# A change to a kernel

A Trainium2 kernel in raw Bass. Each change is traced through the code before it is run; then its result is given, and at the end why.

## The inputs

From the reference program:

~~~python
kernel_name = 'mk_vit_tower_postln_d1_tok_img768_r4_76e0e3'
~~~

The reference program's inputs, by name, type and shape:

~~~text
x: float32 [64, 3, 112, 112]
L0_tok_W: float32 [192, 768]
L0_attn_w_attn: float32 [192, 576]
L0_attn_b_attn: float32 [576]
L0_attn_w_proj: float32 [192, 192]
L0_attn_b_proj: float32 [192]
L0_attn_rel_emb: float32 [511, 16]
L0_ffn_Wg: float32 [8, 192]
L0_ffn_bg: float32 [8]
L0_ffn_Wqkv: float32 [576, 192]
L0_ffn_bqkv: float32 [576]
L0_ffn_Wproj: float32 [192, 192]
L0_ffn_bproj: float32 [192]
L0_ffn_A: float32 [8, 16, 192]
L0_ffn_ba: float32 [8, 16]
L0_ffn_Bm: float32 [8, 576, 16]
L0_ffn_bb: float32 [8, 576]
~~~

## The kernel

This version passes the check below. Parts that the changes do not touch are left out, as marked.

~~~python
from contextlib import ExitStack
import concourse.bass as bass
from concourse import mybir
F32 = mybir.dt.float32
BF16 = mybir.dt.bfloat16
U32 = mybir.dt.uint32
ALU = mybir.AluOpType
ACT = mybir.ActivationFunctionType
AX = mybir.AxisListType
def build(nc, x, tok_w, w_attn, b_attn, w_proj, b_proj, rel_emb, wg, bg, wqkv, bqkv, wproj2, bproj2,
          lora_a, lora_ba, lora_b, lora_bb, out):
    NB, CH, HI, WI = x.shape
    E, PD = tok_w.shape
    PATCH = 16
    HP, WP = HI // PATCH, WI // PATCH
    S = HP * WP
    SEQ = 2
    T = SEQ * S
    TILES = NB // SEQ
    GB = 16
    GROUPS = NB // GB
    GT = GB // SEQ
    GP = HP * GB
    H = 12
# ... lines 25 to 30 stand in the diff
    QKV = 3 * E
    PB = 64
    PP = PB + S
    PAIRS = H // 2
    SCALE = float(D) ** -0.5
# ... lines 36 to 42 stand in the diff
        def sem(name):
            return ctx.enter_context(nc.semaphore(name))
# ... lines 45 to 73 stand in the diff
        lora = sb("lora", [C + 1, 2, ER + NE])
        xb = sb("xb", [GP, CH, PATCH * WI])
        xr = sb("xr", [GP, CH * WP, PATCH * PATCH])
        xt = sb("xt", [128, KX, GB * S])
        hstage = [sb(f"hstage{u}", [T, E]) for u in range(2)]
        h_all = sb("h_all", [T, TILES * E])
        ht_all = sb("ht_all", [C, TILES * 2 * T])
        class Layer:
# ... lines 82 to 90 stand in the diff
                self.sum = sb(f"sum{n}", [PP, H])
                self.rsum = sb(f"rsum{n}", [PP, H])
                self.pt = sb(f"pt{n}", [PP, PAIRS, PP])
                self.yt = sb(f"yt{n}", [C + 1, 2, T])
                self.res = sb(f"res{n}", [T, E])
                self.st = sb(f"st{n}", [T, 6])
                self.pad = sb(f"pad{n}", [1, 1])
                self.mv = sb(f"mv{n}", [T, 2])
                self.lnv = sb(f"lnv{n}", [T, 1])
                self.rstd = sb(f"rstd{n}", [T, 1])
                self.ht_ready = sem(f"ht_ready{n}")
                self.qk_done = sem(f"qk_done{n}")
                self.v_done = sem(f"v_done{n}")
                self.q_ready = sem(f"q_ready{n}")
                self.k_ready = sem(f"k_ready{n}")
                self.kbd_ready = sem(f"kbd_ready{n}")
                self.v_ready = sem(f"v_ready{n}")
                self.scores_done = [sem(f"scores_done{n}_{c}") for c in range(2)]
                self.mx_ready = [sem(f"mx_ready{n}_{c}") for c in range(2)]
                self.sub_ready = [sem(f"sub_ready{n}_{c}") for c in range(2)]
                self.exp_ready = [sem(f"exp_ready{n}_{c}") for c in range(2)]
                self.sum_ready = sem(f"sum_ready{n}")
                self.rsum_ready = sem(f"rsum_ready{n}")
# ... lines 114 to 125 left out
        L1 = Layer(1, 0)
        L2 = Layer(2, 4)
        L2.q_ready = L2.k_ready
        h1s = sb("h1s", [T, E])
        o_sb = sb("o_sb", [T, E])
        hwt = sb("hwt", [ER, 128])
        nmax = sb("nmax", [PP, 1])
        ex = sb("ex", [PP, NE])
        esum = sb("esum", [PP, 1])
        resum = sb("resum", [PP, 1])
        top8 = sb("top8", [PP, 8])
        idx8 = sb("idx8", [PP, 8], U32)
        en = sb("en", [PP, NE])
        pick0 = sb("pick0", [PP, NE])
        pick1 = sb("pick1", [PP, NE])
        comb = sb("comb", [PP, 1 + NE])
        hw = sb("hw", [PP, ER])
        tokw_loaded = sem("tokw_loaded")
        weights_loaded = sem("weights_loaded")
        x_loaded = sem("x_loaded")
        ident_ready = sem("ident_ready")
        rel_zeroed = sem("rel_zeroed")
        pool_step = sem("pool_step")
        consts_ready = sem("consts_ready")
        dve_consts = sem("dve_consts")
        prep_tr = sem("prep_tr")
        prep_act = sem("prep_act")
        prep_dve = sem("prep_dve")
        prep_extra = sem("prep_extra")
        xr_ready = sem("xr_ready")
        xtr_done = sem("xtr_done")
        xt_act = sem("xt_act")
        xt_dve = sem("xt_dve")
        emb_done = sem("emb_done")
        hstage_ready = sem("hstage_ready")
        htr_done = sem("htr_done")
        htall_ready = sem("htall_ready")
        hall_ready = sem("hall_ready")
        tr2_done = sem("tr2_done")
        lora_done = sem("lora_done")
        nmax_ready = sem("nmax_ready")
        ex_ready = sem("ex_ready")
        router_step = sem("router_step")
        hw_ready = sem("hw_ready")
        hwtr_done = sem("hwtr_done")
# ... lines 171 to 177 stand in the diff
                prep.append(([(tokw_raw[:, half, (k + j) * 128:(k + j + 1) * 128], j * C) for j in range(3)],
                             128, 3 * C, tokw[:, k:k + 3, half * C:(half + 1) * C], 1.0))
        TOK_PREP = len(prep)
        for kc in range(2):
            for m in range(0, 6, 3):
                prep.append(([(wqkv_raw[:, m + j, kc * C:(kc + 1) * C], j * C) for j in range(3)],
                             C, 3 * C, w2[0:C, kc, m * C:(m + 3) * C], 1.0))
        for m in range(0, 6, 3):
            prep.append(([(bm_raw[:, m + j, :, :].rearrange("p e r -> p (e r)"), j * C) for j in range(3)],
                         ER, 3 * C, b2[:, m * C:(m + 3) * C], LORA_SCALE))
        for kc in range(2):
            prep.append(([(wproj_raw[:, j, kc * C:(kc + 1) * C], j * C) for j in range(2)],
# ... lines 190 to 197 stand in the diff
        def run(eng, iteration):
            for i in range(STAGES):
                iteration(i, lambda s, i=i: i >= s)
            with eng.Fori(STAGES, TILES) as i:
                iteration(i, lambda s: True)
            for i in range(TILES, TILES + STAGES - 1):
                iteration(i, lambda s, i=i: i - s < TILES)
        def at(eng, semaphore, n):
            if not (isinstance(n, int) and n <= 0):
                eng.wait_ge(semaphore, n)
        block = ctx.enter_context(nc.Block())
        @block.sync
        def _(sp):
            def load_x(g):
                src = x[g * GB:(g + 1) * GB].rearrange("b c (h q) w -> h b c (q w)", q=PATCH)
                for hp in range(HP):
                    sp.dma_start(xb[hp * GB:(hp + 1) * GB], src[hp]).then_inc(x_loaded, 16)
            sp.dma_start(tokw_raw[:], tok_w.rearrange("(h p) k -> p h k", p=C)).then_inc(tokw_loaded, 16)
# ... lines 216 to 239 stand in the diff
            out_rows = out.rearrange("b n e -> (b n) e")
            with sp.Fori(0, TILES) as t:
                sp.wait_ge(L2.ln_ready, t + 1)
                sp.dma_start(out_rows[bass.ds(t * T, T)], o_sb[:]).then_inc(out_stored, 16)
            sp.wait_ge(out_stored, 16 * TILES)
        @block.gpsimd
        def _(pool):
            steps = [0]
            def step(ins):
                steps[0] += 1
# ... lines 250 to 274 stand in the diff
            step(nc.gpsimd.memset(hwt[:], 0.0))
            step(nc.gpsimd.memset(L2.ht[C:C + 1 + NE], 1.0))
            nc.gpsimd.memset(comb[:], 1.0).then_inc(consts_ready, 1)
            with pool.Fori(0, GROUPS) as g:
                for k in range(GT):
                    pool.wait_ge(hstage_ready, g * GT + (k + 1))
                    nc.gpsimd.tensor_copy(h_all[:, bass.ds(g * (GT * E) + k * E, E)],
                                          hstage[k % 2][:]).then_inc(hall_ready, 1)
            def take_input(t):
                if not (isinstance(t, int) and t == 0):
                    pool.wait_ge(L1.v_done, t)
                nc.gpsimd.tensor_copy(
                    L1.ht[0:C].rearrange("p c (s q) -> p c s q", s=2)[:, :, :, 0:S],
                    ht_all[:, bass.ds(t * (2 * T), 2 * T)].rearrange("p (c s j) -> p c s j", c=2, s=SEQ),
                ).then_inc(L1.ht_ready, 1)
            def block_diagonal(L, t):
# ... lines 291 to 302 stand in the diff
            def iteration(i, live):
                if live(0):
                    take_input(i)
                if live(3):
                    block_diagonal(L2, i - 3)
                if live(0):
                    block_diagonal(L1, i)
                if live(1):
                    keep_h1(i - 1)
            pool.wait_ge(htall_ready, TILES)
            pool.wait_ge(prep_tr, N_PREP)
            run(pool, iteration)
        @block.tensor
        def _(pe):
            def transpose_weights(first, last_one):
                for n in range(first, last_one):
                    parts, rows, cols, dst, scale = prep[n]
                    if n >= first + 8:
                        pe.wait_ge(prep_act if n % 2 == 0 else prep_dve, (n - 8) // 2 + 1)
                    for src, col in parts:
                        k = src.shape[0]
                        last = nc.tensor.transpose(
                            ps[0:rows, n % 8, col:col + (cols if len(parts) == 1 else k)], src, ident[0:k, 0:k])
# ... lines 326 to 331 left out
            def htranspose(g, k):
# ... lines 333 to 335 left out
                for c in range(2):
                    last = nc.tensor.transpose(ps[0:C, 6 + k % 2, c * T:(c + 1) * T],
                                               hstage[k % 2][:, c * C:(c + 1) * C], ident[0:T, 0:T])
                last.then_inc(htr_done, 1)
            with pe.Fori(0, GROUPS) as g:
                pe.wait_ge(xr_ready, g * CH + CH)
                for n in range(XE):
                    w, half = n // 2, n % 2
                    if n >= 4:
                        pe.wait_ge(xt_act if n % 2 == 0 else xt_dve, g * WP + ((n - 4) // 2 + 1))
                    for j in range(3):
                        k = half * 3 + j
                        last = nc.tensor.transpose(ps[:, n % 4, j * GP:(j + 1) * GP],
                                                   xr[:, (k // 2) * WP + w, (k % 2) * 128:(k % 2) * 128 + 128],
                                                   ident[0:GP, 0:GP])
                    last.then_inc(xtr_done, 1)
                pe.wait_ge(xt_act, g * WP + WP)
                pe.wait_ge(xt_dve, g * WP + WP)
                for k in range(GT):
                    if k >= 2:
                        pe.wait_ge(hstage_ready, g * GT + (k - 1))
                    for kx in range(KX):
                        last = nc.tensor.matmul(ps[0:T, 4 + k % 2, 0:E], xt[:, kx, k * T:(k + 1) * T],
                                                tokw[:, kx, :], start=(kx == 0), stop=(kx == KX - 1))
                    last.then_inc(emb_done, 1)
                    if k >= 1:
                        htranspose(g, k - 1)
                htranspose(g, GT - 1)
                pe.wait_ge(htall_ready, g * GT + GT)
# ... lines 365 to 406 stand in the diff
                for n, (k, src) in enumerate(chunks):
                    last = nc.tensor.matmul(ps[0:PP, L.bm, 0:E], src[:, 0:PP], w_of(n)[0:k, 2 * E:3 * E],
                                            start=(n == 0), stop=(n == len(chunks) - 1))
                last.then_inc(L.v_done, 1)
            def transpose_probs(L, t):
                pf = L.p[:].rearrange("p h j -> p (h j)")
                for c in range(2):
                    at(pe, L.p_ready[c], t + 1)
                    for g in range(3):
                        k = (3 * c + g) * 128
                        last = nc.tensor.transpose(ps[0:PP, L.bs + c, g * PP:(g + 1) * PP], pf[:, k:k + PP],
                                                   ident[0:PP, 0:PP])
                    last.then_inc(L.ptr_done[c], 1)
            def weigh_values(L, t):
                at(pe, L.v_ready, t + 1)
                for c in range(2):
                    at(pe, L.pt_ready[c], t + 1)
                    for g in range(3):
                        for s in range(SEQ):
                            last = nc.tensor.matmul(
                                ps[32 * g:32 * g + 32, L.bs + c, s * S:(s + 1) * S],
                                L.vbd[0:PP, s, 32 * (3 * c + g):32 * (3 * c + g) + 32],
                                L.pt[:, 3 * c + g, s * PB:s * PB + S], start=True, stop=True)
                    last.then_inc(L.pv_done[c], 1)
            def out_project(L, w, t):
                at(pe, L.yt_ready, t + 1)
                for c, k in ((0, C + 1), (1, C)):
                    last = nc.tensor.matmul(ps[0:T, L.bs, 0:E], L.yt[0:k, c, :], w[0:k, c, :],
                                            start=(c == 0), stop=(c == 1))
                last.then_inc(L.proj_done, 1)
            def transpose_h1(t):
                at(pe, L1.ln_ready, t + 1)
                if not (isinstance(t, int) and t + 2 > TILES):
                    at(pe, L1.v_ready, t + 2)
                for c in range(2):
                    last = nc.tensor.transpose(ps[0:C, L1.bm, c * T:(c + 1) * T], h1s[:, c * C:(c + 1) * C],
                                               ident[0:T, 0:T])
                last.then_inc(tr2_done, 1)
            def route(t):
                at(pe, L2.ht_ready, t + 1)
                at(pe, L2.v_ready, t)
                for c, k in ((0, C + 1), (1, C)):
                    last = nc.tensor.matmul(ps[0:PP, L2.bm, 0:ER + NE], L2.ht[0:k, c, 0:PP],
                                            lora[0:k, c, :], start=(c == 0), stop=(c == 1))
                last.then_inc(lora_done, 1)
            def transpose_hw(t):
                at(pe, hw_ready, t + 1)
                nc.tensor.transpose(ps[0:1 + NE, L2.bm, 128:128 + PP], comb[:], ident[0:PP, 0:PP])
                nc.tensor.transpose(ps[0:ER, L2.bm, 0:PP], hw[:], ident[0:PP, 0:PP]).then_inc(hwtr_done, 1)
            def tokens_of(buffer):
                return buffer.rearrange("p (s q) -> p s q", s=2)[:, :, 0:S]
            chunks1 = [(C, L1.ht[0:C, 0, :]), (C, L1.ht[0:C, 1, :])]
            chunks2 = [(C + 1 + NE, L2.ht[:, 0, :]), (C, L2.ht[0:C, 1, :]), (ER, hwt[:, :])]
# ... lines 460 to 466 stand in the diff
                    scores(L1, b)
                if live(4):
                    transpose_probs(L2, e)
                if live(2):
                    transpose_h1(c)
                if live(0):
                    project_qk(L1, [(C, ht_all[:, bass.ds(a * (2 * T) + n * T, T)]) for n in range(2)], w_of1, a)
                if live(4):
                    weigh_values(L2, e)
                if live(0):
                    at(pe, L1.ht_ready, a + 1)
                    at(pe, L2.ht_ready, a - 1)
                    project_v(L1, chunks1, w_of1, a)
                if live(4):
                    out_project(L2, p2, e)
                if live(2):
                    route(c)
                if live(1):
                    transpose_probs(L1, b)
                if live(3):
                    scores(L2, d, (0,))
                if live(1):
# ... lines 489 to 493 left out
                if live(2):
                    transpose_hw(c)
                    project_qk2(c)
                    project_v(L2, chunks2, w_of2, c)
# ... lines 498 to 500 left out
        def _(act):
            nc.scalar.preload_act_table_set("natural_log_exp_and_others")
            def copy_weights(first, last_one):
                for n in range(first, last_one):
                    parts, rows, cols, dst, scale = prep[n]
                    if n % 2 == 0:
                        act.wait_ge(prep_tr, n + 1)
                        src = ps[0:rows, n % 8, 0:cols]
                        if len(dst.shape) == 3:
                            src = src.rearrange("p (a b) -> p a b", a=dst.shape[1])
                        nc.scalar.activation(dst, src, ACT.Copy, scale=scale).then_inc(prep_act, 1)
            copy_weights(0, TOK_PREP)
            with act.Fori(0, GROUPS) as g:
                for w in range(WP):
                    act.wait_ge(xtr_done, g * XE + (2 * w + 1))
                    for j in range(3):
                        last = nc.scalar.copy(
                            xt_view[:, j, :, :, w],
                            ps[:, (2 * w) % 4, j * GP:(j + 1) * GP].rearrange("p (h b) -> p h b", h=HP))
                    last.then_inc(xt_act, 1)
                for k in range(GT):
                    act.wait_ge(emb_done, g * GT + (k + 1))
                    if k >= 2:
                        act.wait_ge(htr_done, g * GT + (k - 1))
                        act.wait_ge(hall_ready, g * GT + (k - 1))
                    nc.scalar.copy(hstage[k % 2][:], ps[0:T, 4 + k % 2, 0:E]).then_inc(hstage_ready, 1)
                act.wait_ge(htr_done, g * GT + GT)
                act.wait_ge(hall_ready, g * GT + GT)
            copy_weights(TOK_PREP, N_PREP)
# ... lines 530 to 550 stand in the diff
                src = ps[:, L.bm, 0:E].rearrange("p (g e d) -> p g e d", g=PAIRS, e=2)
                for s in range(SEQ):
                    dst = L.vbd[:, s, :].rearrange("p (g e d) -> p g e d", g=PAIRS, e=2)
                    for e in range(2):
                        last = nc.scalar.copy(dst[e * PB:e * PB + S, :, e, :], src[s * PB:s * PB + S, :, e, :])
                last.then_inc(L.v_ready, 1)
            def take_pt(L, t):
                for c in range(2):
                    at(act, L.ptr_done[c], t + 1)
                    nc.scalar.copy(L.pt[:, 3 * c:3 * c + 3, :].rearrange("p g i -> p (g i)"),
                                   ps[0:PP, L.bs + c, 0:3 * PP]).then_inc(L.pt_ready[c], 1)
            def take_y(L, t):
                at(act, L.proj_done, t)
                for c in range(2):
# ... lines 565 to 571 stand in the diff
            def take_h1(t):
                at(act, tr2_done, t + 1)
                at(act, L2.v_done, t)
                nc.scalar.copy(L2.ht[0:C].rearrange("p c (s q) -> p c s q", s=2)[:, :, :, 0:S],
                               ps[0:C, L1.bm, 0:2 * T].rearrange("p (c s j) -> p c s j", c=2, s=SEQ)
                               ).then_inc(L2.ht_ready, 1)
            def router_exp(t):
                at(act, nmax_ready, t + 1)
                nc.scalar.activation(ex[:], ps[0:PP, L2.bm, ER:ER + NE], ACT.Exp, bias=nmax[:, 0:1],
                                     accum_out=esum[:, 0:1]).then_inc(ex_ready, 1)
            def take_hw(t):
                at(act, hwtr_done, t + 1)
                nc.scalar.copy(L2.ht[C:C + 1 + NE, 0, 0:PP], ps[0:1 + NE, L2.bm, 128:128 + PP])
                nc.scalar.copy(hwt[:, 0:PP], ps[0:ER, L2.bm, 0:PP]).then_inc(hwt_ready, 1)
            def inverse_deviation(L, t):
                at(act, L.mv_ready, t + 1)
                at(act, L.ln_ready, t)
                nc.scalar.activation(L.lnv[:], L.mv[:, 1:2], ACT.Ln, bias=eps_col[:, 0:1]).then_inc(L.lnv_ready, 1)
                at(act, L.lnv_ready, t + 1)
                nc.scalar.activation(L.rstd[:], L.lnv[:], ACT.Exp, scale=-0.5).then_inc(L.rstd_ready, 1)
            act.wait_ge(prep_extra, 1)
            def iteration(i, live):
# ... lines 594 to 629 left out
        def _(dve):
            def copy_weights(first, last_one):
                for n in range(first, last_one):
                    parts, rows, cols, dst, scale = prep[n]
                    if n % 2 == 1:
                        dve.wait_ge(prep_tr, n + 1)
                        src = ps[0:rows, n % 8, 0:cols]
                        if len(dst.shape) == 3:
                            src = src.rearrange("p (a b) -> p a b", a=dst.shape[1])
                        if scale == 1.0:
                            last = nc.vector.tensor_copy(dst, src)
                        else:
                            last = nc.vector.tensor_scalar(dst, src, scale, None, ALU.mult)
# ... lines 643 to 649 left out
            def take_pixels(g):
                for w in range(WP):
                    dve.wait_ge(xtr_done, g * XE + (2 * w + 2))
                    for j in range(3):
                        last = nc.vector.tensor_copy(
                            xt_view[:, 3 + j, :, :, w],
                            ps[:, (2 * w + 1) % 4, j * GP:(j + 1) * GP].rearrange("p (h b) -> p h b", h=HP))
                    last.then_inc(xt_dve, 1)
            def take_ht(g):
                for k in range(GT):
                    dve.wait_ge(htr_done, g * GT + (k + 1))
                    nc.vector.tensor_copy(ht_all[:, bass.ds(g * (GT * 2 * T) + k * 2 * T, 2 * T)],
                                          ps[0:C, 6 + k % 2, 0:2 * T]).then_inc(htall_ready, 1)
            copy_weights(0, TOK_PREP)
            regroup(16 * HP)
            with dve.Fori(0, GROUPS - 1) as g:
                take_pixels(g)
                regroup(g * (16 * HP) + 2 * 16 * HP)
                take_ht(g)
            take_pixels(GROUPS - 1)
            take_ht(GROUPS - 1)
            copy_weights(TOK_PREP, N_PREP)
            dve.wait_ge(consts_ready, 1)
# ... lines 673 to 721 stand in the diff
                    at(dve, h1_kept, t + 1)
                nc.vector.tensor_tensor(L.res[:], ps[0:T, L.bs, 0:E], h_all[:, bass.ds(t * E, E)],
                                        ALU.add).then_inc(L.res_ready, 1)
            def ln_stats(L, t):
                at(dve, L.res_ready, t + 1)
                nc.vector.bn_stats(L.st[:], L.res[:]).then_inc(L.st_ready, 1)
            def ln_aggregate(L, t):
                at(dve, L.st_ready, t + 1)
                nc.vector.memset(L.pad[:], 0.0)
                nc.vector.bn_aggr(L.mv[:], L.st[:]).then_inc(L.mv_ready, 1)
            def ln_apply(L, t):
                at(dve, L.rstd_ready, t + 1)
                if L is L1:
                    at(dve, tr2_done, t)
                    at(dve, h1_kept, t)
                    nc.vector.tensor_scalar(h1s[:], L.res[:], L.mv[:, 0:1], L.rstd[:, 0:1], ALU.subtract,
                                            ALU.mult).then_inc(L.ln_ready, 1)
                else:
                    at(dve, out_stored, t * 16)
                    nc.vector.tensor_scalar(o_sb[:], L.res[:], L.mv[:, 0:1], L.rstd[:, 0:1], ALU.subtract,
                                            ALU.mult).then_inc(L.ln_ready, 1)
            def router_max(t):
                at(dve, lora_done, t + 1)
                nc.vector.tensor_reduce(nmax[:], ps[0:PP, L2.bm, ER:ER + NE], AX.X, ALU.max,
                                        negate=True).then_inc(nmax_ready, 1)
            RS = 4
            def combine(t):
                def step(ins, k):
                    ins.then_inc(router_step, 1)
                    at(dve, router_step, t * RS + k)
                at(dve, ex_ready, t + 1)
                nc.vector.reciprocal(resum[:], esum[:])
                step(nc.vector.max(top8[:], ex[:]), 1)
                nc.vector.tensor_scalar(en[:], ex[:], resum[:, 0:1], None, ALU.mult)
                step(nc.vector.max_index(idx8[:], top8[:], ex[:]), 2)
                nc.vector.scalar_tensor_tensor(out=pick0[:], in0=iota8[:], scalar=idx8[:, 0:1], in1=en[:],
                                               op0=ALU.is_equal, op1=ALU.mult)
                step(nc.vector.scalar_tensor_tensor(out=pick1[:], in0=iota8[:], scalar=idx8[:, 1:2], in1=en[:],
                                                    op0=ALU.is_equal, op1=ALU.mult), 3)
                step(nc.vector.tensor_tensor(comb[:, 1:1 + NE], pick0[:], pick1[:], ALU.add), 4)
                nc.vector.tensor_tensor(
                    hw[:].rearrange("p (e r) -> p e r", e=NE),
                    ps[0:PP, L2.bm, 0:ER].rearrange("p (e r) -> p e r", e=NE),
                    comb[:, 1:1 + NE][:, :, None].to_broadcast([PP, NE, R]), ALU.mult).then_inc(hw_ready, 1)
# ... lines 766 to 817 left out
_OUT = ((64, 49, 192), 'float32')
def kernel(**inputs):
# ... lines 820 to 825 left out
    for name in _INS:
        a = _np.ascontiguousarray(inputs[name])
        arrays[f"in_{name}"] = a
        args.append(nc.dram_tensor(f"in_{name}", a.shape, _mybir.dt.from_np(a.dtype), kind="ExternalInput").ap())
    args.append(nc.dram_tensor("out_0", _OUT[0], _mybir.dt.from_np(_np.dtype(_OUT[1])), kind="ExternalOutput").ap())
# ... lines 831 to 833 left out
~~~

## The check

Each version is built for the chip and then run in the instruction-level simulator with its race detector on. The run must end, and the outputs must be finite and agree with the reference within bounds. A version can fail by a data race, a semaphore race, a deadlock, NaN or inf, wrong values, a read of memory that it has not written, or a refusal by the build. The simulator fills memory that was never written with NaN and refuses most reads of bytes that still belong to an earlier tile.

## Change 1, to the kernel above

~~~diff
--- before.py
+++ after.py
@@ -25,6 +25,11 @@
     D = E // H
     C = E // 2
     HC = H // 2
+    F = 128
+    H0 = F // D
+    F1 = E - F
+    HEADS = ((0, H0), (H0, H))
+    ORDER = ((0, 0, F), (F, E, F), (2 * F, F, F1), (2 * F + F1, E + F, F1 + E))
     KX = PD // 128
     NE, R, _ = lora_a.shape
     ER = NE * R
@@ -36,7 +41,7 @@
     LORA_SCALE = 32 / R
     EPS = 1e-5
     NEG = -1e30
-    assert PD == KX * 128 and S <= PB and D * 2 == 32 and ER == 128 and 6 * 98 == H * S
+    assert PD == KX * 128 and S <= PB and D * 2 == 32 and ER == 128 and 2 * F1 == 128 and E == 2 * C
     with ExitStack() as ctx:
         def sb(name, shape, dt=F32):
             return ctx.enter_context(nc.sbuf_tensor(name, shape, dt))
@@ -45,29 +50,30 @@
         ps = ctx.enter_context(nc.psum_tensor("ps", [128, 8, 512], F32))
         ident = sb("ident", [128, 128])
         ident_bf = sb("ident_bf", [128, 128], BF16)
-        causal = sb("causal", [128, HC * S], BF16)
-        headmask = sb("headmask", [C, HC])
+        causal = sb("causal", [128, H0 * S], BF16)
+        headmask = sb("headmask", [F, H0])
+        headmask1 = sb("headmask1", [2 * F1, H - H0])
         iota8i = sb("iota8i", [PP, NE], mybir.dt.int32)
         iota8 = sb("iota8", [PP, NE])
         eps_col = sb("eps_col", [T, 1])
         two_rows = sb("two_rows", [1 + NE, 1])
         tokw_raw = sb("tokw_raw", [C, 2, PD])
-        raw = [sb(f"raw{n}", [C, 2 * SEQ * HC * S]) for n in range(2)]
-        wqkv_raw = raw[0][:, 0:6 * E].rearrange("p (m k) -> p m k", m=6)
-        wproj_raw = raw[1][:, 0:2 * E].rearrange("p (m k) -> p m k", m=2)
-        bm_raw = raw[1][:, 2 * E:2 * E + 6 * ER].rearrange("p (m e r) -> p m e r", m=6, e=NE)
+        raw = [sb(f"raw{n}", [128, 6 * E]) for n in range(2)]
+        wqkv_raw = raw[0][0:C, 0:6 * E].rearrange("p (m k) -> p m k", m=6)
+        wproj_raw = raw[1][0:C, 0:2 * E].rearrange("p (m k) -> p m k", m=2)
+        bm_raw = raw[1][0:C, 2 * E:2 * E + 6 * ER].rearrange("p (m e r) -> p m e r", m=6, e=NE)
         a_raw = sb("a_raw", [ER, E])
         g_raw = sb("g_raw", [NE, E])
-        b6_raw = sb("b6_raw", [6, C])
-        rel_raw = sb("rel_raw", [S, HC, D])
+        b_raw = sb("b_raw", [6, 128])
+        rel_raw = sb("rel_raw", [S, H0, D])
         ext_raw = sb("ext_raw", [1 + NE, QKV])
         tokw = sb("tokw", [128, KX, E])
         w1 = sb("w1", [C, 2, QKV])
         p1 = sb("p1", [C + 1, 2, E])
-        b6 = sb("b6", [C, 6])
-        qbias = sb("qbias", [C, 2])
-        relt = sb("relt", [C, S])
-        relk = sb("relk", [C, 2, S])
+        b6 = sb("b6", [128, 6])
+        qbias = sb("qbias", [128, 2])
+        relt = sb("relt", [128, S])
+        relk = sb("relk", [128, 2, S])
         w2 = sb("w2", [C + 1 + NE, 2, QKV])
         b2 = sb("b2", [ER, QKV])
         p2 = sb("p2", [C + 1, 2, E])
@@ -82,9 +88,11 @@
             def __init__(self, n, bank):
                 self.bq, self.bm, self.bs = bank, bank + 1, bank + 2
                 self.ht = sb(f"ht{n}", [C + 1 + NE, 2, 128])
-                self.qk = sb(f"qk{n}", [C, 4, T])
-                self.qt, self.kt = self.qk[:, 0:2, :], self.qk[:, 2:4, :]
-                self.kbd = raw[n - 1][:].rearrange("p (c s h j) -> p c s h j", c=2, s=SEQ, h=HC)
+                self.qk = sb(f"qk{n}", [F, 2, T])
+                self.q1 = sb(f"q1_{n}", [2 * F1, 128])
+                self.k1 = sb(f"k1_{n}", [2 * F1, S])
+                self.kbd = raw[n - 1][:, 0:SEQ * H0 * S].rearrange("p (s h j) -> p s h j", s=SEQ, h=H0)
+                self.kbd1 = raw[n - 1][:, SEQ * H0 * S:(SEQ * H0 + H - H0) * S].rearrange("p (h j) -> p h j", h=H - H0)
                 self.vbd = sb(f"vbd{n}", [128, SEQ, E])
                 self.mx = sb(f"mx{n}", [PP, H])
                 self.p = sb(f"probs{n}", [PP, H, 64])
@@ -171,7 +179,14 @@
         hwt_ready = sem("hwt_ready")
         h1_kept = sem("h1_kept")
         out_stored = sem("out_stored")
-        W_DMAS = 27
+        BLOCKS = []
+        for here, there, count in ORDER:
+            while count > 0:
+                m, p = here // C, here % C
+                n = min(count, C - p)
+                BLOCKS.append((m, p, there, n))
+                here, there, count = here + n, there + n, count - n
+        W_DMAS = 3 * len(ORDER) + 2 * len(BLOCKS) + H0 + 16
         prep = []
         for half in range(2):
             for k in range(0, KX, 3):
@@ -190,8 +205,8 @@
                          C, 2 * C, p2[0:C, kc, :], 1.0))
             prep.append(([(a_raw[:, kc * C:(kc + 1) * C], 0), (g_raw[:, kc * C:(kc + 1) * C], ER)],
                          C, ER + NE, lora[0:C, kc, :], 1.0))
-        prep.append(([(b6_raw[:, :], 0)], C, 6, b6[:, :], 1.0))
-        prep.append(([(rel_raw[:, :, :].rearrange("p h d -> p (h d)"), 0)], C, S, relt[:, :], 1.0))
+        prep.append(([(b_raw[:, :], 0)], 128, 6, b6[:, :], 1.0))
+        prep.append(([(rel_raw[:, :, :].rearrange("p h d -> p (h d)"), 0)], 128, S, relt[:, :], 1.0))
         N_PREP = len(prep)
         XE = 2 * WP
         STAGES = 5
@@ -216,24 +231,29 @@
             load_x(0)
             def load_w(dst, src):
                 sp.dma_start(dst, src).then_inc(weights_loaded, 16)
-            load_w(w1[:], w_attn.rearrange("(k p) n -> p k n", p=C))
+            for here, there, n in ORDER:
+                load_w(w1[:, :, here:here + n], w_attn[:, there:there + n].rearrange("(k p) n -> p k n", p=C))
+            sp.wait_ge(rel_zeroed, 2)
             load_w(p1[0:C], w_proj.rearrange("(k p) n -> p k n", p=C))
             load_w(p1[C:C + 1, 0, :], b_proj.unsqueeze(0))
-            load_w(b6_raw[:], b_attn.rearrange("(m p) -> m p", p=C))
-            sp.wait_ge(rel_zeroed, 1)
-            for h in range(HC):
+            for row, col, first, n in ((0, 0, 0, F), (1, 0, E, F), (2, 0, F, F1), (2, F1, F, F1),
+                                       (3, 0, E + F, F1), (3, F1, E + F, F1), (4, 0, 2 * E, C), (5, 0, 2 * E + C, C)):
+                load_w(b_raw[row:row + 1, col:col + n], b_attn[first:first + n].unsqueeze(0))
+            for h in range(H0):
                 load_w(rel_raw[1:S, h, :], rel_emb[0:S - 1])
-            load_w(wqkv_raw, wqkv.rearrange("(m p) k -> p m k", p=C))
-            load_w(ext_raw[0:1], bqkv.unsqueeze(0))
-            load_w(ext_raw[1:1 + NE], lora_bb)
+            for m, p, there, n in BLOCKS:
+                load_w(wqkv_raw[p:p + n, m, :], wqkv[there:there + n])
+            for here, there, n in ORDER:
+                load_w(ext_raw[0:1, here:here + n], bqkv[there:there + n].unsqueeze(0))
+                load_w(ext_raw[1:1 + NE, here:here + n], lora_bb[:, there:there + n])
             load_w(wproj_raw, wproj2.rearrange("(m p) k -> p m k", p=C))
             load_w(p2[C:C + 1, 0, :], bproj2.unsqueeze(0))
             load_w(a_raw[:], lora_a.rearrange("e r k -> (e r) k"))
             load_w(g_raw[:], wg)
             load_w(lora[C:C + 1, 0, 0:ER], lora_ba.rearrange("e r -> (e r)").unsqueeze(0))
             load_w(lora[C:C + 1, 0, ER:ER + NE], bg.unsqueeze(0))
-            for e in range(NE):
-                load_w(bm_raw[:, :, e, :], lora_b[e].rearrange("(m p) r -> p m r", p=C))
+            for m, p, there, n in BLOCKS:
+                load_w(bm_raw[p:p + n, m], lora_b[:, there:there + n, :].rearrange("e p r -> p e r"))
             for g in range(1, GROUPS):
                 sp.wait_ge(xr_ready, CH * g)
                 load_x(g)
@@ -250,25 +270,28 @@
                 ins.then_inc(pool_step, 1)
                 pool.wait_ge(pool_step, steps[0])
             nc.gpsimd.memset(rel_raw[:], 0.0).then_inc(rel_zeroed, 1)
+            nc.gpsimd.memset(b_raw[:], 0.0).then_inc(rel_zeroed, 1)
             step(nc.gpsimd.memset(ident[:], 0.0))
             step(nc.gpsimd.affine_select(out=ident[:], in_=ident[:], compare_op=ALU.not_equal, fill=1.0,
                                          base=0, pattern=[[-1, 128]], channel_multiplier=1))
             nc.gpsimd.tensor_copy(ident_bf[:], ident[:]).then_inc(ident_ready, 1)
             step(nc.gpsimd.memset(causal[:], 0.0))
-            cz = causal[:].rearrange("p (h j) -> p h j", h=HC)
+            cz = causal[:].rearrange("p (h j) -> p h j", h=H0)
             for p0 in (0, PB):
                 step(nc.gpsimd.affine_select(out=cz[p0:p0 + 64], in_=cz[p0:p0 + 64], compare_op=ALU.is_ge, fill=NEG,
-                                             base=0, pattern=[[0, HC], [-1, S]], channel_multiplier=1))
+                                             base=0, pattern=[[0, H0], [-1, S]], channel_multiplier=1))
             step(nc.gpsimd.memset(headmask[:], 1.0))
             step(nc.gpsimd.affine_select(out=headmask[:], in_=headmask[:], compare_op=ALU.is_ge, fill=0.0,
-                                         base=0, pattern=[[-D, HC]], channel_multiplier=1))
+                                         base=0, pattern=[[-D, H0]], channel_multiplier=1))
             step(nc.gpsimd.affine_select(out=headmask[:], in_=headmask[:], compare_op=ALU.is_ge, fill=0.0,
-                                         base=D - 1, pattern=[[D, HC]], channel_multiplier=-1))
+                                         base=D - 1, pattern=[[D, H0]], channel_multiplier=-1))
+            step(nc.gpsimd.tensor_tensor(headmask1[:], headmask[:, 0:H - H0], headmask[:, H - H0:H0], ALU.add))
             step(nc.gpsimd.iota(iota8i[:], pattern=[[1, NE]], base=0, channel_multiplier=0))
             step(nc.gpsimd.tensor_copy(iota8[:], iota8i[:]))
             for L in (L1, L2):
                 step(nc.gpsimd.memset(L.ht[:], 0.0))
                 step(nc.gpsimd.memset(L.vbd[:], 0.0))
+                step(nc.gpsimd.memset(L.q1[:], 0.0))
                 step(nc.gpsimd.memset(L.p[:], 0.0))
                 step(nc.gpsimd.memset(L.yt[C:C + 1], 1.0))
             step(nc.gpsimd.memset(eps_col[:], EPS))
@@ -291,12 +314,13 @@
                 pool.wait_ge(L.k_ready, t + 1)
                 if not (isinstance(t, int) and t == 0):
                     pool.wait_ge(L.scores_done[1], t)
-                for c in range(2):
-                    last = nc.gpsimd.tensor_tensor(
-                        L.kbd[:, c],
-                        L.kt[:, c, :].rearrange("p (s j) -> p s j", s=SEQ)[:, :, None, :].to_broadcast([C, SEQ, HC, S]),
-                        headmask[:, None, :, None].to_broadcast([C, SEQ, HC, S]), ALU.mult)
-                last.then_inc(L.kbd_ready, 1)
+                nc.gpsimd.tensor_tensor(
+                    L.kbd,
+                    L.qk[:, 1, :].rearrange("p (s j) -> p s j", s=SEQ)[:, :, None, :].to_broadcast([F, SEQ, H0, S]),
+                    headmask[:, None, :, None].to_broadcast([F, SEQ, H0, S]), ALU.mult)
+                nc.gpsimd.tensor_tensor(
+                    L.kbd1, L.k1[:, None, :].to_broadcast([2 * F1, H - H0, S]),
+                    headmask1[:, :, None].to_broadcast([2 * F1, H - H0, S]), ALU.mult).then_inc(L.kbd_ready, 1)
             def keep_h1(t):
                 pool.wait_ge(L1.ln_ready, t + 1)
                 nc.gpsimd.tensor_copy(h_all[:, bass.ds(t * E, E)], h1s[:]).then_inc(h1_kept, 1)
@@ -365,42 +389,46 @@
             pe.wait_ge(weights_loaded, 16 * W_DMAS)
             transpose_weights(TOK_PREP, N_PREP)
             pe.wait_ge(consts_ready, 1)
-            pe.wait_ge(prep_extra, 4)
+            pe.wait_ge(prep_extra, 7)
             def scores(L, t, halves=(0, 1)):
                 if halves[0] == 0:
                     at(pe, L.q_ready, t + 1)
                     at(pe, L.kbd_ready, t + 1)
                     at(pe, L.res_ready, t)
                 for c in halves:
+                    cols = (HEADS[c][1] - HEADS[c][0]) * S
                     if L is L1:
-                        nc.tensor.matmul(ps[:, L.bs + c, 0:HC * S], ident_bf[:], causal[:], start=True, stop=False)
-                    for s in range(SEQ):
-                        last = nc.tensor.matmul(ps[s * PB:s * PB + S, L.bs + c, 0:HC * S],
-                                                L.qt[:, c, s * S:(s + 1) * S],
-                                                L.kbd[:, c, s].rearrange("p h j -> p (h j)"),
-                                                start=(L is L2), stop=True)
+                        nc.tensor.matmul(ps[:, L.bs + c, 0:cols], ident_bf[:], causal[:, 0:cols], start=True, stop=False)
+                    if c == 0:
+                        for s in range(SEQ):
+                            last = nc.tensor.matmul(ps[s * PB:s * PB + S, L.bs, 0:cols], L.qk[:, 0, s * S:(s + 1) * S],
+                                                    L.kbd[:, s].rearrange("p h j -> p (h j)"),
+                                                    start=(L is L2), stop=True)
+                    else:
+                        last = nc.tensor.matmul(ps[0:PP, L.bs + 1, 0:cols], L.q1[:, 0:PP],
+                                                L.kbd1.rearrange("p h j -> p (h j)"), start=(L is L2), stop=True)
                     last.then_inc(L.scores_done[c], 1)
             def project_qk(L, chunks, w_of, t):
                 at(pe, L.q_ready, t)
                 at(pe, L.k_ready, t)
-                for m in range(4):
+                for m in range(3):
                     for n, (k, src) in enumerate(chunks):
                         last = nc.tensor.matmul(
-                            ps[0:C, L.bq, m * T:(m + 1) * T], w_of(n)[0:k, m * C:(m + 1) * C], src,
+                            ps[:, L.bq, m * T:(m + 1) * T], w_of(n)[0:k, m * 128:(m + 1) * 128], src,
                             start=(n == 0), stop=(n == len(chunks) - 1))
                 last.then_inc(L.qk_done, 1)
             def project_qk2(t):
                 at(pe, L2.k_ready, t)
                 def part(m, n, start, stop):
                     k, src = chunks2[n]
-                    return nc.tensor.matmul(ps[0:C, L2.bq, m * T:(m + 1) * T], w_of2(n)[0:k, m * C:(m + 1) * C],
+                    return nc.tensor.matmul(ps[:, L2.bq, m * T:(m + 1) * T], w_of2(n)[0:k, m * 128:(m + 1) * 128],
                                             tokens_of(src), start=start, stop=stop)
-                for m in range(4):
+                for m in range(3):
                     part(m, 1, m == 0, False)
                 at(pe, hwt_ready, t + 1)
-                for m in range(4):
+                for m in range(3):
                     part(m, 0, False, False)
-                    last = part(m, 2, False, m == 3)
+                    last = part(m, 2, False, m == 2)
                 last.then_inc(L2.qk_done, 1)
             def project_v(L, chunks, w_of, t):
                 at(pe, L.v_ready, t)
@@ -460,7 +488,7 @@
             w_of1 = lambda n: w1[:, n, :]
             w_of2 = lambda n: b2[:, :] if n == 2 else w2[:, n, :]
             for c in range(2):
-                last = nc.tensor.matmul(ps[:, L2.bs + c, 0:HC * S], ident_bf[:], causal[:], start=True, stop=True)
+                last = nc.tensor.matmul(ps[:, L2.bs + c, 0:H0 * S], ident_bf[:], causal[:], start=True, stop=True)
             def iteration(i, live):
                 a, b, c, d, e = i, i - 1, i - 2, i - 3, i - 4
                 if live(1):
@@ -530,21 +558,27 @@
             act.wait_ge(consts_ready, 1)
             def exponent(L, t, c):
                 at(act, L.sub_ready[c], t + 1)
-                p = L.p[:, c * HC:(c + 1) * HC, 0:S]
+                p = L.p[:, HEADS[c][0]:HEADS[c][1], 0:S]
                 nc.scalar.activation(p, p, ACT.Exp).then_inc(L.exp_ready[c], 1)
             def take_q(t):
                 at(act, L1.qk_done, t + 1)
                 at(act, L1.scores_done[1], t)
-                for c in range(2):
-                    last = nc.scalar.activation(L1.qt[:, c, :], ps[0:C, L1.bq, c * T:(c + 1) * T],
-                                                ACT.Identity, scale=SCALE, bias=qbias[:, c:c + 1])
+                nc.scalar.activation(L1.qk[:, 0, :], ps[:, L1.bq, 0:T], ACT.Identity, scale=SCALE, bias=qbias[:, 0:1])
+                for s in range(SEQ):
+                    last = nc.scalar.activation(L1.q1[s * F1:(s + 1) * F1, s * PB:s * PB + S],
+                                                ps[0:F1, L1.bq, 2 * T + s * S:2 * T + (s + 1) * S],
+                                                ACT.Identity, scale=SCALE, bias=qbias[0:F1, 1:2])
                 last.then_inc(L1.q_ready, 1)
             def take_qk(t):
                 at(act, L2.qk_done, t + 1)
                 at(act, L2.scores_done[1], t)
                 at(act, L2.kbd_ready, t)
-                nc.scalar.copy(L2.qk[:].rearrange("p c t -> p (c t)"),
-                               ps[0:C, L2.bq, 0:4 * T]).then_inc(L2.k_ready, 1)
+                nc.scalar.copy(L2.qk[:].rearrange("p c t -> p (c t)"), ps[:, L2.bq, 0:2 * T])
+                for s in range(SEQ):
+                    cols = slice(2 * T + s * S, 2 * T + (s + 1) * S)
+                    nc.scalar.copy(L2.q1[s * F1:(s + 1) * F1, s * PB:s * PB + S], ps[0:F1, L2.bq, cols])
+                    last = nc.scalar.copy(L2.k1[s * F1:(s + 1) * F1, :], ps[F1:2 * F1, L2.bq, cols])
+                last.then_inc(L2.k_ready, 1)
             def take_v(L, t):
                 at(act, L.v_done, t + 1)
                 at(act, L.pv_done[1], t)
@@ -565,7 +599,7 @@
                     at(act, L.pv_done[c], t + 1)
                     if L is L1:
                         last = nc.scalar.activation(L.yt[0:C, c, :], ps[0:C, L.bs + c, 0:T], ACT.Identity,
-                                                    bias=b6[:, 4 + c:5 + c])
+                                                    bias=b6[0:C, 4 + c:5 + c])
                     else:
                         last = nc.scalar.copy(L.yt[0:C, c, :], ps[0:C, L.bs + c, 0:T])
                 last.then_inc(L.yt_ready, 1)
@@ -673,49 +707,60 @@
             dve.wait_ge(prep_dve, N_PREP // 2)
             dve.wait_ge(prep_act, (N_PREP + 1) // 2)
             for c in range(2):
-                nc.vector.tensor_scalar(relk[:, c, :], relt[:], b6[:, 2 + c:3 + c], None, ALU.add)
+                nc.vector.tensor_scalar(relk[:, c, :], relt[:], b6[:, 2 * c + 1:2 * c + 2], None, ALU.add)
             nc.vector.memset(two_rows[:], LORA_SCALE).then_inc(dve_consts, 1)
             dve.wait_ge(dve_consts, 1)
             nc.vector.memset(two_rows[0:1], 1.0).then_inc(dve_consts, 1)
             dve.wait_ge(dve_consts, 2)
             nc.vector.tensor_scalar(w2[C:C + 1 + NE, 0, :], ext_raw[:], two_rows[:, 0:1], None, ALU.mult)
-            nc.vector.tensor_scalar(qbias[:], b6[:, 0:2], SCALE, None, ALU.mult).then_inc(prep_extra, 1)
+            nc.vector.tensor_scalar(qbias[:], b6[:].rearrange("p (c two) -> p c two", two=2)[:, 0:2, 0], SCALE, None,
+                                    ALU.mult).then_inc(prep_extra, 1)
             dve.wait_ge(prep_extra, 1)
-            for w in (w2[:, 0, 0:E], w2[0:C, 1, 0:E], b2[:, 0:E]):
-                nc.vector.tensor_scalar(w, w, SCALE, None, ALU.mult).then_inc(prep_extra, 1)
+            for queries in (slice(0, F), slice(2 * F, 2 * F + F1)):
+                for w in (w2[:, 0, queries], w2[0:C, 1, queries], b2[:, queries]):
+                    nc.vector.tensor_scalar(w, w, SCALE, None, ALU.mult).then_inc(prep_extra, 1)
             dve.wait_ge(hall_ready, TILES)
             def largest(L, t, c):
                 at(dve, L.scores_done[c], t + 1)
-                nc.vector.tensor_reduce(L.mx[:, c * HC:(c + 1) * HC],
-                                        ps[0:PP, L.bs + c, 0:HC * S].rearrange("p (h j) -> p h j", h=HC), AX.X,
+                lo, hi = HEADS[c]
+                nc.vector.tensor_reduce(L.mx[:, lo:hi],
+                                        ps[0:PP, L.bs + c, 0:(hi - lo) * S].rearrange("p (h j) -> p h j", j=S), AX.X,
                                         ALU.max).then_inc(L.mx_ready[c], 1)
             def subtract(L, t, c):
                 at(dve, L.mx_ready[c], t + 1)
                 at(dve, L.ptr_done[1], t)
+                lo, hi = HEADS[c]
                 nc.vector.tensor_tensor(
-                    L.p[:, c * HC:(c + 1) * HC, 0:S],
-                    ps[0:PP, L.bs + c, 0:HC * S].rearrange("p (h j) -> p h j", h=HC),
-                    L.mx[:, c * HC:(c + 1) * HC, None].to_broadcast([PP, HC, S]),
+                    L.p[:, lo:hi, 0:S],
+                    ps[0:PP, L.bs + c, 0:(hi - lo) * S].rearrange("p (h j) -> p h j", j=S),
+                    L.mx[:, lo:hi, None].to_broadcast([PP, hi - lo, S]),
                     ALU.subtract).then_inc(L.sub_ready[c], 1)
             def sum_probs(L, t, c):
                 at(dve, L.exp_ready[c], t + 1)
-                nc.vector.tensor_reduce(L.sum[:, c * HC:(c + 1) * HC], L.p[:, c * HC:(c + 1) * HC, 0:S], AX.X,
+                lo, hi = HEADS[c]
+                nc.vector.tensor_reduce(L.sum[:, lo:hi], L.p[:, lo:hi, 0:S], AX.X,
                                         ALU.add).then_inc(L.sum_ready, 1)
             def invert_sums(L, t):
                 dve.wait_ge(L.sum_ready, 2 * t + 2)
                 nc.vector.reciprocal(L.rsum[:], L.sum[:]).then_inc(L.rsum_ready, 1)
             def scale_probs(L, t, c):
                 at(dve, L.rsum_ready, t + 1)
-                p = L.p[:, c * HC:(c + 1) * HC, 0:S]
-                nc.vector.tensor_tensor(p, p, L.rsum[:, c * HC:(c + 1) * HC, None].to_broadcast([PP, HC, S]),
+                lo, hi = HEADS[c]
+                p = L.p[:, lo:hi, 0:S]
+                nc.vector.tensor_tensor(p, p, L.rsum[:, lo:hi, None].to_broadcast([PP, hi - lo, S]),
                                         ALU.mult).then_inc(L.p_ready[c], 1)
             def take_k(t):
                 at(dve, L1.q_ready, t + 1)
                 at(dve, L1.kbd_ready, t)
                 nc.vector.tensor_tensor(
-                    L1.kt.rearrange("p c (s j) -> p c s j", s=SEQ),
-                    ps[0:C, L1.bq, 2 * T:4 * T].rearrange("p (c s j) -> p c s j", c=2, s=SEQ),
-                    relk[:, :, None, :].to_broadcast([C, 2, SEQ, S]), ALU.add).then_inc(L1.k_ready, 1)
+                    L1.qk[:, 1, :].rearrange("p (s j) -> p s j", s=SEQ),
+                    ps[:, L1.bq, T:2 * T].rearrange("p (s j) -> p s j", s=SEQ),
+                    relk[:, 0:1, :].to_broadcast([F, SEQ, S]), ALU.add)
+                for s in range(SEQ):
+                    last = nc.vector.tensor_tensor(L1.k1[s * F1:(s + 1) * F1, :],
+                                                   ps[F1:2 * F1, L1.bq, 2 * T + s * S:2 * T + (s + 1) * S],
+                                                   relk[F1:2 * F1, 1, :], ALU.add)
+                last.then_inc(L1.k_ready, 1)
             def add_residual(L, t):
                 at(dve, L.proj_done, t + 1)
                 if L is L2:
~~~

### Trace

1. Hunks in order, with E=192, H=12, S=49, T=98, PP=113, C=96, D=16.
 - Constants: F=128, H0=8, F1=64, `HEADS`=((0,8),(8,12)), `ORDER`; the assert changes.
 - Buffers: `causal` [128,392], `headmask` [128,8], new `headmask1` [128,4], `raw` [128,1152], `b_raw`, `rel_raw`, `b6`, `qbias`, `relt`, `relk` widen.
 - Layer: `qk` [128,2,98], new `q1` [128,128], `k1` [128,49]; `kbd` and `kbd1` views of `raw`.
 - `BLOCKS`, `W_DMAS`, two `prep` entries.
 - SP: permuted weight loads, `rel_zeroed` 2.
 - Pool: second `rel_zeroed` increment, masks, `q1` memset, `block_diagonal`.
 - PE: `prep_extra` 7, `scores`, three-block `project_qk` and `project_qk2`, opening L2 matmuls.
 - ACT: `exponent`, `take_q`, `take_qk`, the bias in `take_y`.
 - DVE: `relk`, `qbias`, six scalings, softmax head ranges, `take_k`.

2. Column order. `ORDER` = (0,0,128), (128,192,128), (256,128,64), (320,320,256). New columns 0..127 are q heads 0-7, 128..255 k heads 0-7, 256..319 q heads 8-11, 320..383 k heads 8-11, and 384..575 v in its old place. `project_v` still takes `2 * E:3 * E` = 384..575, so v keeps its order.

3. DMA count. `BLOCKS` splits at multiples of 96: (0,0,0,96), (1,0,96,32), (1,32,192,64), (2,0,256,64), (2,64,128,32), (3,0,160,32), (3,32,320,64), (4,0,384,96), (5,0,480,96): nine entries. Issued: w1 4, p1 2, b_raw 8, rel 8, wqkv 9, ext 8, wproj 1, p2 1, a 1, g 1, lora 2, bm 9, in all 54. `W_DMAS` = 12+18+8+16 = 54. The wait for 16*54 is exact. Every (m,p) row of `wqkv_raw` and `bm_raw` is covered once, and both use the same permutation as `ext_raw`.

4. Is `b_raw` or `rel_raw` overwritten by its memset after a load? `sp.wait_ge(rel_zeroed, 2)` stands before both loads; the two Pool memsets are the only increments. Pool waits on nothing before them, so no cycle arises. Rows 4 and 5 of `b_raw` fill 96 columns and columns 96..127 stay zero; the transpose reads no unwritten byte.

5. Biases. `b6` columns are q0, k0, q1 twice, k1 twice, v0, v1. `qbias` takes columns 0 and 2 through `[:, 0:2, 0]`. `relk[:, c]` uses columns 1 and 3. Eight repeats of the 16-wide embedding make `relt[p]` depend on p mod 16, so partitions 64..127 serve heads 8-11. The v bias is `b6[0:C, 4 + c:5 + c]`. These agree.

6. `prep_extra`: one increment with `qbias`, then two slices times three weights, six more: 7. PE waits for 7, ACT for 1. Slices 0:128 and 256:320 are exactly the q columns, and `dve.wait_ge(prep_extra, 1)` follows the `w2` row write and `qbias`.

7. Views on `raw`. `kbd` takes 2*8*49 = 784 elements, `kbd1` 4*49 = 196, ending at 980 of 1152. The raw weights end at 1152 in both tensors. Pool overwrites them only after `pool.wait_ge(prep_tr, N_PREP)`, when all transposes have read them.

8. Masks. `headmask[p,h]` is 1 for p//16 = h. Adding columns 0:4 and 4:8 puts p//16 mod 4 into `headmask1`; partitions 64..127 repeat heads 0..3 of the group, matching `k1` with sequence s at partitions 64s. `step` waits after each Pool instruction, as the Trainium skill asks for Pool read-after-write across cores.

9. Projection. `ps[:, L.bq, m * T:(m + 1) * T]` for m=0,1,2 ends at 294 fp32, inside one bank. Block m=2 holds columns 256..383: rows 0..63 are q1 and rows 64..127 are k1. In `project_qk` each group closes before the next start. In `project_qk2` only m=0 of the first pass starts; it clears the bits of the whole bank over all four quadrants, so m=1 and m=2 overwrite first and later parts add. The Trainium skill's page on PSUM states that zero region, and permits one start for disjoint columns.

10. `take_q`: ACT reads PSUM rows 0:64 and writes `q1` at partitions 0 and 64, columns 0:49 and 64:113. Both starts are legal quadrant starts, and the bias starts with the input at 0. The waits are `qk_done` t+1 and `scores_done[1]` t. At t=0 the memset of `q1` must precede: `act.wait_ge(consts_ready, 1)` follows that Pool `step`. Thus `q1[:, 0:PP]` has zeros off the two blocks, and columns 49..63 are zero, not unwritten.

11. `take_k`: DVE reads `ps[F1:2 * F1]` and `relk[F1:2 * F1]`, one PSUM and one SBUF input, both at partition 64; the output starts at 0 or 64. It waits for `q_ready` t+1, so ACT has left bank bq, and for `kbd_ready` t, so Pool has read the older `k1` and `qk[:, 1]`. `k_ready` sits on the last write. For L2, `take_qk` writes `qk`, `q1` and `k1` behind `scores_done[1]` and `kbd_ready`, with one increment after the last copy.

12. Does Pool overwrite `kbd` under a live `scores`? `block_diagonal` waits for `scores_done[1]` t; PE completes matmuls in order, so both halves are done. At t=1 it waits for 1, the first trip's second half. `kbd_ready` rides on the second tensor_tensor; each core takes its share of the first one before the second, so its completion covers both.

13. `scores`: c=0 has 392 columns, K=128, output rows 0..48 and 64..112. c=1 has 196 columns, stationary `q1[:, 0:113]`. Row 64s+i meets only partitions 64s..64s+63, so each sequence sees its own keys. For L1 the mask matmul starts the group and both adds follow. 392 fp32 is 1568 bytes, within a bank.

14. L2, c=0: rows 49..63 are never written by `scores`, yet `largest` reads 113 rows by 392 columns. Are columns 294..391 defined? The opening matmul writes `0:H0 * S` = 392 columns on all partitions of both banks. Later values there are finite transposes and projections; subtracting the row maximum keeps exp at most 1. Those query columns of `pt` fall outside `s * PB:s * PB + S`. No NaN and no effect.

15. Head split 8/4 against transposes split 6/6. `transpose_probs` c=0 uses heads 0-5, inside `p_ready[0]`. c=1 uses heads 6-11: heads 6 and 7 come under `p_ready[0]`, already waited on by the same queue, and 8-11 under `p_ready[1]`. Bank bs is rewritten after `subtract` c=0, and bank bs+1 after `subtract` c=1. The next `subtract` waits for `ptr_done[1]` t, which covers heads 6 and 7 as well. `sum_ready` still counts two per trip.

16. Space: per partition, causal +196, masks +24, b_raw and rel_raw +256, raw -192, and per layer qk -784 with q1 +512 and k1 +196. Net growth is near 130 bytes, too small to matter. Pool's `[128, 2, 8, 49]` pattern has three free dims, the same rank as before. No Pool operand lies in PSUM.

17. Weighing: no fault remains. The left-out iteration lines order the second L2 half and are not changed by the diff. The riskiest new access is the full read of `q1[:, 0:PP]`, closed by the `q1` memset under `consts_ready`; next is heads 6 and 7 in the second transpose half, closed by the earlier `at(pe, L.p_ready[c], t + 1)` with c=0. The forecast is that the version passes.

Verdict before the run: it passes the check (chance of passing: 88 in 100).

### Result

The version passed the check.

## Why change 1 passed

A near version failed with a semaphore race:

~~~text
SemaphoreRace: PE (I-606) waits for semaphore $167 weights_loaded >= 832, which can be met by SP (I-66) (incremented it to 96), SP (I-67) (incremented it to 112), SP (I-68) (incremented it to 128), SP (I-69) (incremented it to 144), SP (I-70) (incremented it to 160), SP (I-71) (incremented it to 176), SP (I-72) (incremented it to 192), SP (I-73) (incremented it to 208), SP (I-74) (incremented it to 224), SP (I-75) (incremented it to 240), SP (I-76) (incremented it to 256), SP (I-77) (incremented it to 272), SP (I-78) (incremented it to 288), SP (I-79) (incremented it to 304), SP (I-80) (incremented it to 320), SP (I-81) (incremented it to 336), SP (I-82) (incremented it to 352), SP (I-83) (i [cut]
~~~

From that version to this one:

~~~diff
--- before.py
+++ after.py
@@ -187,5 +187,5 @@
                 BLOCKS.append((m, p, there, n))
                 here, there, count = here + n, there + n, count - n
-        W_DMAS = 3 * len(ORDER) + 2 * len(BLOCKS) + H0 + 14
+        W_DMAS = 3 * len(ORDER) + 2 * len(BLOCKS) + H0 + 16
         prep = []
         for half in range(2):
~~~

The easiest place to break was the DMA count. PE waits once, at `pe.wait_ge(weights_loaded, 16 * W_DMAS)`, before it transposes the weights, and the change replaced the constant 27 by a formula while splitting the loads.

The SP loads number 4 for `w1`, 2 for `p1`, 8 for `b_raw`, 8 for `rel_raw`, 9 for `wqkv_raw`, 8 for `ext_raw`, 1 each for `wproj_raw`, the `p2` row, `a_raw` and `g_raw`, 2 for `lora`, and 9 for `bm_raw`: 54. The formula ending in `+ 16` gives 12 + 18 + 8 + 16 = 54, so PE waits for 864, which only all of them reach.

The near version ended in `+ 14`: 52 loads, 832, the value in its message. Any 52 of the 54 complete loads reach 832, so the wait can be met by more than one set of their increments; which two are left out is not fixed. The message lists many SP increments that can meet it, and is cut. The rule comes from the message, and the Trainium skill's page on DMA agrees: a queue's DMAs need not complete in issue order, so a partial total does not tell which data landed.

The trace in hindsight. The forecast was right. Step 3 decided it: nine `BLOCKS` entries, 54 loads and 54 from the formula all recount, and its "exact" wait is what the near version lacks. The net growth in step 16 recounts to 132 bytes per partition. Step 17 rests partly on the left-out iteration lines, for the order of the second L2 half. The result settles, for the simulator, the heads 6 and 7 crossing of step 15, rows 49..63 of step 14 and the `q1` zeros of step 10; it settles nothing about the chip.

To carry over. When a change splits or regroups loads that share one completion semaphore, count every issued DMA and compare it with the waited total; a total that is too small can be met by more than one set of their increments, unless the increments it leaves out are ordered after the wait or after those it counts.
